# A change to a kernel

A Trainium2 kernel in Tile. Each change is traced through the code before it is run; then its result is given, and at the end why.

## The inputs

From the reference program:

~~~python
kernel_name = 'mk_perceiver_d1_seqx_r4_4cc269'
~~~

The reference program's inputs, by name, type and shape:

~~~text
x: float32 [8, 64, 512]
ctx_2048: float32 [8, 1601, 512]
L0_xattn_ln_w: float32 [512]
L0_xattn_ln_b: float32 [512]
L0_xattn_wq: float32 [2048, 512]
L0_xattn_wq_scale: float32 []
L0_xattn_q_in_scale: float32 [512]
L0_xattn_wqx: float32 [2048, 512]
L0_xattn_wqx_scale: float32 []
L0_xattn_qx_in_scale: float32 [512]
L0_xattn_wk: float32 [1024, 512]
L0_xattn_wk_scale: float32 []
L0_xattn_k_in_scale: float32 [512]
L0_xattn_wv: float32 [1024, 512]
L0_xattn_wv_scale: float32 []
L0_xattn_v_in_scale: float32 [512]
L0_xattn_w_kv_x: float32 [2048, 512]
L0_xattn_qln_w: float32 [128]
L0_xattn_qln_b: float32 [128]
L0_xattn_kln_w: float32 [128]
L0_xattn_kln_b: float32 [128]
L0_xattn_qxln_w: float32 [128]
L0_xattn_qxln_b: float32 [128]
L0_xattn_kxln_w: float32 [128]
L0_xattn_kxln_b: float32 [128]
L0_xattn_wproj: float32 [512, 4096]
L0_xattn_proj_w_scale: float32 []
L0_xattn_proj_in_scale: float32 []
L0_xattn_proj_smooth: float32 [4096]
L0_attn_w_qkv: float32 [512, 8192]
L0_attn_w_z: float32 [512, 4096]
L0_attn_w_b: float32 [512, 32]
L0_attn_w_a: float32 [512, 32]
L0_attn_conv_w: float32 [8192, 4]
L0_attn_dt_bias: float32 [32]
L0_attn_a_log: float32 [32]
L0_attn_norm_w: float32 [128]
L0_attn_w_out: float32 [4096, 512]
L0_ffn_gate_w: float32 [8, 512]
L0_ffn_w1: float32 [8, 1024, 512]
L0_ffn_w2: float32 [8, 512, 1024]
L0_ffn_w3: float32 [8, 1024, 512]
~~~

## The kernel

This version passes the check below. Parts that the changes do not touch are left out, as marked.

~~~python
import math
from contextlib import ExitStack
import concourse.bass as bass
import concourse.tile as tile
from concourse import mybir
from concourse.masks import make_identity
F32 = mybir.dt.float32
F16 = mybir.dt.float16
BF = mybir.dt.bfloat16
U16 = mybir.dt.uint16
AF = mybir.ActivationFunctionType
ALU = mybir.AluOpType
AX = mybir.AxisListType
PSUM = bass.MemoryType.PSUM
DRAM = bass.MemoryType.DRAM
B, S, H, G, D, SC = 8, 64, 512, 8, 128, 1601
NTOK = B * S
TCH = [(t, min(128, SC - t)) for t in range(0, SC, 128)]
NT = len(TCH)
KBLK = [(0, 404), (404, 404), (808, 404), (1212, 389)]
SCP = NT * 128
ISQ = 1.0 / math.sqrt(D)
WS = 64.0
PSC = 1024.0
class Kern:
    CAP = 192
    def __init__(self, nc, tc, I, out, dbg=None):
        self.nc, self.tc, self.I, self.out, self.dbg = nc, tc, I, out, dbg or {}
        self.uid = 0
    def t(self, pool, shape, dt, tag, bufs=None):
        self.uid += 1
        kw = {} if bufs is None else {"bufs": bufs}
        return pool.tile(shape, dt, tag=tag, name=f"{tag}_{self.uid}", **kw)
    def dump(self, name, ap, where=None):
        if name in self.dbg:
            d = self.dbg[name]
            self.nc.sync.dma_start(d if where is None else d[where], ap)
    def rsqrt(self, pool, src, shape, tag):
        o = self.t(pool, shape, F32, tag)
        n = 1
        for s in shape[1:]:
            n *= s
        if len(shape) == 2:
            e = self.mhalf[: shape[0], :n]
        else:
            e = self.mhalf[: shape[0], :n].rearrange("p (a b) -> p a b", a=shape[1])
        self.nc.gpsimd.tensor_tensor(o, src, e, ALU.pow)
        return o
    def consts(self, pool):
        nc = self.nc
        self.ident = self.t(pool, [128, 128], F32, "ident")
        make_identity(nc, self.ident)
        self.mhalf = self.t(pool, [128, 64], F32, "mhalf")
        nc.gpsimd.memset(self.mhalf, -0.5)
        self.ones = self.t(pool, [128, 1], F16, "ones16")
        nc.gpsimd.memset(self.ones, 1.0)
    def col(self, pool, name, n, tag):
        t = self.t(pool, [128, n], F32, tag)
        self.nc.scalar.dma_start(t, self.I[name])
        return t
    def bc(self, pool, name, n, tag):
        t = self.t(pool, [128, n], F32, tag)
        self.nc.scalar.dma_start(t, self.I[name].broadcast_to([128, n]))
        return t
    def layer_stats(self, sp, x, n, eps, tag, bias_scale=1.0):
        nc = self.nc
        st = self.t(sp, [128, n, 6], F32, tag + "st")
        mv = self.t(sp, [128, n, 2], F32, tag + "mv")
        for c in range(n):
            nc.vector.bn_stats(st[:, c, :], x[:, c, :])
        for c in range(n):
            nc.vector.bn_aggr(mv[:, c, :], st[:, c, :])
        ve = self.t(sp, [128, n], F32, tag + "ve")
        nc.vector.tensor_scalar(ve, mv[:, :, 1], 1.0, eps, ALU.mult, ALU.add)
        rs = self.rsqrt(sp, ve, [128, n], tag + "rs")
        return mv, rs
    def normalize(self, out, x, mv, rs, n):
        for c in range(n):
            self.nc.vector.tensor_scalar(
                out[:, c, :], x[:, c, :], mv[:, c, 0:1], rs[:, c : c + 1], ALU.subtract, ALU.mult
            )
    def fp8(self, pool, y, out, shape, tag):
        nc = self.nc
        nc.vector.tensor_scalar(y, y, -448.0, None, ALU.max)
        e = self.t(pool, shape, BF, tag + "e", bufs=1)
        nc.vector.tensor_scalar(e.bitcast(U16), y.bitcast(U16), 0x7F80, None, ALU.bitwise_and)
        m = self.t(pool, shape, F32, tag + "m", bufs=1)
        nc.vector.tensor_scalar(m, e, 2.0**-6, 1.5 * 2.0**20, ALU.max, ALU.mult)
        s = self.t(pool, shape, F32, tag + "s", bufs=1)
        nc.vector.tensor_tensor(s, y, m, ALU.add)
        nc.gpsimd.tensor_tensor(out, s, m, ALU.subtract)
    def phase_x(self):
        nc, tc, I = self.nc, self.tc, self.I
        GP = 2
        f2 = lambda x: x.rearrange("p a b -> p (a b)")
        with ExitStack() as c:
            P = lambda n, b, **k: c.enter_context(tc.tile_pool(name=n, bufs=b, **k))
            one, sm, wk, cx = P("xone", 1), P("xsm", 3), P("xwk", 2), P("xcx", 2)
            pk, psc, po = P("xpk", 2, space=PSUM), P("xpsc", 2, space=PSUM), P("xpo", 2, space=PSUM)
            pv, px = P("xpv", 1, space=PSUM), P("xpx", 1, space=PSUM)
            names = ("qx", "q", "k", "v")
            lw, lb = self.col(one, "L0_xattn_ln_w", 4, "lw"), self.col(one, "L0_xattn_ln_b", 4, "lb")
            isc = {n: self.col(one, f"L0_xattn_{n}_in_scale", 4, "isc" + n) for n in names}
            wsc = {n: self.bc(one, f"L0_xattn_w{n}_scale", 1, "wsc" + n) for n in names}
            lnw = {n: self.col(one, f"L0_xattn_{n}ln_w", 1, "lnw" + n) for n in ("qx", "q", "k", "kx")}
            lnb = {n: self.col(one, f"L0_xattn_{n}ln_b", 1, "lnb" + n) for n in ("qx", "q", "k", "kx")}
            rsm = self.col(one, "L0_xattn_proj_smooth", 32, "rsm")
            nc.vector.reciprocal(rsm, rsm)
            nc.vector.tensor_scalar(rsm, rsm, 1.0 / (PSC * WS), None, ALU.mult)
            kw, kb = lnw["kx"], lnb["kx"]
            kb2 = [self.t(one, [128, 1], F16, f"kb{i}") for i in range(2)]
            nc.scalar.copy(kb2[0], kb)
            nc.vector.tensor_tensor(kb2[1], kb, kb2[0], ALU.subtract)
            def split_kv(j):
                for ic in range(4):
                    st = self.t(wk, [128, 8, 128], F32, "s")
                    nc.sync.dma_start(
                        f2(st), I["L0_xattn_w_kv_x"][ic * 128 : (ic + 1) * 128, j * 1024 : (j + 1) * 1024]
                    )
                    if j == 0:
                        m = self.t(sm, [128, 8], F32, "wm")
                        nc.vector.tensor_reduce(m, st, AX.X, ALU.add)
                        nc.vector.tensor_scalar(m, m, 1.0 / 128, None, ALU.mult)
                        nc.vector.tensor_tensor(st, st, m.unsqueeze(2).broadcast_to([128, 8, 128]), ALU.subtract)
                    hl = [self.t(wk, [128, 8, 128], F16, f"P{i}", bufs=1) for i in range(2)]
                    nc.scalar.activation(hl[0], st, AF.Copy, scale=WS)
                    nc.vector.scalar_tensor_tensor(out=hl[1], in0=st, scalar=WS, in1=hl[0], op0=ALU.mult, op1=ALU.subtract)
                    for i in range(2):
                        nc.sync.dma_start(self.kvD[j, :, :, i, ic, :].rearrange("g p d -> p g d"), hl[i])
            def load_kv(j, g):
                w = self.t(cx, [128, 2, 4, 128], F16, "wkx" if j == 0 else "wvx")
                nc.sync.dma_start(w, self.kvD[j, g])
                return w
            xc = [self.t(wk, [128, 2, 512], F32, f"pT{i}") for i in range(2)]
            for k in range(4):
                nc.sync.dma_start(xc[k // 2][:, k % 2, :], I["x"][k * 128 : (k + 1) * 128, :])
            for _ in range(2):
                for i in range(2):
                    mv, rs = self.layer_stats(sm, xc[i], 2, 1e-5, "la")
                    self.normalize(xc[i], xc[i], mv, rs, 2)
            hT = [self.t(wk, [128, 2, 512], F32, f"pT{i}") for i in range(2)]
            for ic in range(4):
                p = self.t(po, [128, 4, 128], F32, "po")
                for k in range(4):
                    nc.tensor.transpose(p[:, k, :], xc[k // 2][:, k % 2, ic * 128 : (ic + 1) * 128], self.ident)
                nc.scalar.activation(
                    hT[ic // 2][:, ic % 2, :], f2(p), AF.Identity, scale=lw[:, ic : ic + 1], bias=lb[:, ic : ic + 1]
                )
            def quantize(name):
                rsc = self.t(sm, [128, 4], F32, "rsc")
                nc.vector.reciprocal(rsc, isc[name])
                xq = self.t(one, [128, 4, 512], F16, "xq" + name)
                for ic in range(4):
                    for o in (slice(0, 256), slice(256, 512)):
                        y = self.t(wk, [128, 256], BF, "ybf", bufs=1)
                        nc.vector.tensor_scalar(
                            y, hT[ic // 2][:, ic % 2, o], rsc[:, ic : ic + 1], 448.0, ALU.mult, ALU.min
                        )
                        self.fp8(wk, y, xq[:, ic, o], [128, 256], "fo")
                return xq
            def norm_heads(p, name, n, q):
                st, mv = self.t(sm, [128, 4, 6], F32, "lst"), self.t(sm, [128, 4, 2], F32, "lmv")
                for a in range(n):
                    nc.vector.bn_stats(st[:, a, :], p[:, a, :])
                for a in range(n):
                    nc.vector.bn_aggr(mv[:, a, :], st[:, a, :])
                ve, nm = self.t(sm, [128, 4], F32, "lve"), self.t(sm, [128, 4], F32, "lnm")
                for a, w in ((slice(0, n), wsc[name]),) if name != "qk" else ((slice(0, 2), wsc["q"]), (slice(2, 3), wsc["k"])):
                    nc.vector.tensor_scalar(ve[:, a], mv[:, a, 1], w, w, ALU.mult, ALU.mult)
                nc.vector.tensor_scalar(ve[:, :n], ve[:, :n], 1e-5, None, ALU.add)
                rs = self.rsqrt(sm, ve[:, :n], [128, n], "lrs")
                for a, w in ((slice(0, n), wsc[name]),) if name != "qk" else ((slice(0, 2), wsc["q"]), (slice(2, 3), wsc["k"])):
                    nc.vector.tensor_scalar(rs[:, a], rs[:, a], w, None, ALU.mult)
                nc.vector.scalar_tensor_tensor(out=nm[:, :n], in0=mv[:, :n, 0], scalar=-1.0, in1=rs, op0=ALU.mult, op1=ALU.mult)
                for a in range(n):
                    nc.scalar.activation(q[:, a, :], p[:, a, :], AF.Identity, scale=rs[:, a : a + 1], bias=nm[:, a : a + 1])
            def parts(w, l, wst, s):
                nc.scalar.activation(w, wst, AF.Identity, scale=s)
                nc.vector.scalar_tensor_tensor(out=l, in0=wst, scalar=s, in1=w, op0=ALU.mult, op1=ALU.subtract)
            def queries(ob, xq):
                W = [self.t(wk, [128, 4, 512], F16, f"w{i}", bufs=1) for i in range(2)]
                for o in (slice(0, 256), slice(256, 512)):
                    wst = self.t(wk, [128, 4, 256], F32, "wst", bufs=1)
                    nc.sync.dma_start(
                        wst, I["L0_xattn_wqx"][:, ob * 512 + o.start : ob * 512 + o.stop].rearrange("(c p) o -> p c o", p=128)
                    )
                    for ic in range(4):
                        parts(W[0][:, ic, o], W[1][:, ic, o], wst[:, ic, :], isc["qx"][:, ic : ic + 1])
                for k in range(4):
                    p = self.t(psc, [128, 4, 128], F32, "psc")
                    for ic in range(4):
                        for j in range(2):
                            nc.tensor.matmul(
                                f2(p), xq[:, ic, k * 128 : (k + 1) * 128], W[j][:, ic, :],
                                start=(ic == 0 and j == 0), stop=(ic == 3 and j == 1),
                            )
                    q = self.t(wk, [128, 4, 128], F32, "pT1")
                    norm_heads(p, "qx", 4, q)
                    p2 = self.t(po, [128, 4, 128], F32, "po")
                    for a in range(4):
                        nc.tensor.transpose(p2[:, a, :], q[:, a, :], self.ident)
                    n32 = self.t(wk, [128, 2, 4, 64], F32, "oT0")
                    nc.scalar.activation(
                        n32, p2.rearrange("p a (b s) -> p b a s", b=2), AF.Identity, scale=lnw["qx"], bias=lnb["qx"]
                    )
                    st = [self.t(wk, [128, 2, 4, 64], F16, f"sqk{i}", bufs=1) for i in range(2)]
                    nc.scalar.copy(st[0], n32)
                    nc.gpsimd.tensor_tensor(st[1], n32, st[0], ALU.subtract)
                    for i in range(2):
                        nc.sync.dma_start(
                            self.qxD[2 * k : 2 * k + 2, i, :, ob * 4 : ob * 4 + 4, :].rearrange("b d h s -> d b h s"), st[i]
                        )
            xq, GW = {}, {}
            def group_weights(g):
                W = [self.t(wk, [128, 4, 512], F16, f"w{i}", bufs=1) for i in range(2)]
                for n, o, m in (("q", 0, 256), ("k", 256, 128), ("v", 384, 128)):
                    wst = self.t(wk, [128, 4, 256], F32, "wst", bufs=1)
                    nc.sync.dma_start(
                        wst[:, :, :m], I[f"L0_xattn_w{n}"][:, g * m : (g + 1) * m].rearrange("(c p) o -> p c o", p=128)
                    )
                    for ic in range(4):
                        parts(W[0][:, ic, o : o + m], W[1][:, ic, o : o + m], wst[:, ic, :m], isc[n][:, ic : ic + 1])
                GW[g] = W
# ... lines 224 to 228 left out
            def attend(g, k):
                W = GW[g]
                p = self.t(px, [128, 4, 128], F32, "px")
                for n, o, m in (("q", 0, 2), ("k", 2, 1), ("v", 3, 1)):
                    for ic in range(4):
                        for j in range(2):
                            nc.tensor.matmul(
                                f2(p[:, o : o + m, :]), xq[n][:, ic, k * 128 : (k + 1) * 128], W[j][:, ic, o * 128 : (o + m) * 128],
                                start=(ic == 0 and j == 0), stop=(ic == 3 and j == 1),
                            )
                v = [self.t(wk, [128, 128], F16, f"sv{i}", bufs=1) for i in range(2)]
                nc.scalar.activation(v[0], p[:, 3, :], AF.Identity, scale=vsc)
                nc.vector.scalar_tensor_tensor(out=v[1], in0=p[:, 3, :], scalar=vsc, in1=v[0], op0=ALU.mult, op1=ALU.subtract)
                q = self.t(wk, [128, 3, 128], F32, "sq32", bufs=1)
                norm_heads(p, "qk", 3, q)
                yield
                p = self.t(px, [128, 3, 128], F32, "px")
                for a in range(3):
                    nc.tensor.transpose(p[:, a, :], q[:, a, :], self.ident)
                n32 = self.t(wk, [128, 3, 128], F32, "sq32", bufs=1)
                nc.scalar.activation(n32[:, 0:2, :], p[:, 0:2, :], AF.Identity, scale=lnw["q"], bias=lnb["q"])
                nc.scalar.activation(n32[:, 2, :], p[:, 2, :], AF.Identity, scale=lnw["k"], bias=lnb["k"])
# ... lines 251 to 280 left out
                yield
            cT, cN, qx = {}, {}, {}
            def load(b):
                hs, ls = [], []
                for ic in range(4):
                    h, l = self.t(cx, [128, SC], F16, "cTh", bufs=5), self.t(cx, [128, SC], F16, "cTl", bufs=5)
                    for t0, tn in ((0, 401), (401, 400), (801, 400), (1201, 400)):
                        st = self.t(cx, [128, 512], F32, "cst")[:, :tn]
                        ts = slice(t0, t0 + tn)
                        nc.sync.dma_start(st, I["ctxT"][b, ic * 128 : (ic + 1) * 128, ts])
                        nc.scalar.copy(h[:, ts], st)
                        nc.gpsimd.tensor_tensor(l[:, ts], st, h[:, ts], ALU.subtract)
                    hs.append(h)
                    ls.append(l)
                cT[b] = (hs, ls)
            def load_n(b):
                hs, ls = [], []
                for t0, tn in TCH:
                    st = self.t(cx, [128, 512], F32, "cst")
                    nc.sync.dma_start(st[:tn], I["ctx"][b, t0 : t0 + tn, :])
                    h, l = self.t(cx, [128, 512], F16, "cNh", bufs=14), self.t(cx, [128, 512], F16, "cNl", bufs=14)
                    nc.scalar.copy(h[:tn], st[:tn])
                    nc.gpsimd.tensor_tensor(l[:tn], st[:tn], h[:tn], ALU.subtract)
                    hs.append(h)
                    ls.append(l)
                cN[b] = (hs, ls)
            def load_q(b):
                qx[b] = self.t(cx, [128, 2, 16, 64], F16, "qx", bufs=1)
                nc.sync.dma_start(qx[b], self.qxD[b].rearrange("i d h s -> d i h s"))
            st = {}
            def stage_k(n):
                b, g = divmod(n, G)
                kh, kl = self.t(wk, [128, SC], F16, "kh", bufs=3), self.t(wk, [128, SC], F16, "kl", bufs=3)
                sqh, sql = self.t(wk, [128, SCP], F16, "sqh", bufs=1), self.t(wk, [128, SCP], F16, "sql", bufs=1)
                nc.gpsimd.memset(sqh[:, SC:], 0.0)
                nc.gpsimd.memset(sql[:, SC:], 0.0)
                w = load_kv(0, g)
                for t0, tn in KBLK:
                    p = self.t(pk, [128, 512], F32, "pk")[:, :tn]
                    ts = slice(t0, t0 + tn)
                    for ic in range(4):
                        self.mm3(p, [w[:, i, ic, :] for i in range(2)], [z[ic][:, ts] for z in cT[b]], ic == 0, ic == 3)
                    nc.scalar.activation(kh[:, ts], p, AF.Identity, scale=kw)
                    sq = self.t(wk, [128, 404], F32, "sq")[:, :tn]
                    nc.scalar.activation(sq, p, AF.Square, scale=1.0 / 16)
                    nc.vector.scalar_tensor_tensor(
                        out=kl[:, ts], in0=p, scalar=kw, in1=kh[:, ts], op0=ALU.mult, op1=ALU.subtract
                    )
                    nc.gpsimd.tensor_scalar(sqh[:, ts], sq, 1.0, 0.0, ALU.mult, ALU.add)
                    nc.gpsimd.tensor_tensor(sql[:, ts], sq, sqh[:, ts], ALU.subtract)
                st[n] = dict(kh=kh, kl=kl, sqh=sqh, sql=sql)
            def stage_v(n):
# ... lines 333 to 335 left out
                for j in range(NT):
                    for i, q in enumerate((z["sqh"], z["sql"])):
                        nc.tensor.matmul(p[:, j : j + 1], q[:, j * 128 : j * 128 + 128], self.ones, start=i == 0, stop=i == 1)
                q2 = qx[b][:, :, 2 * g : 2 * g + 2, :].rearrange("p i h s -> p i (h s)")
                for i, (a, x) in enumerate(((0, 0), (0, 1), (1, 0))):
                    nc.tensor.matmul(p[:, 15:16], q2[:, a, :], kb2[x], start=i == 0, stop=i == 2)
# ... lines 342 to 346 left out
            def stage_b(n):
                z = st[n]
                p = self.t(pv, [NT, 128], F32, "pv")
                nc.tensor.transpose(p, z["r"], self.ident)
                rr = self.t(sm, [NT, 128], F32, "rr")
                nc.vector.tensor_copy(rr, p)
                nc.sync.dma_start(self.rsD[n].rearrange("o (j p) -> (o j) p", j=NT), rr)
                rb = self.t(wk, [128, SCP], F32, "rb", bufs=1)
                nc.sync.dma_start(rb, self.rsD[n].broadcast_to([128, SCP]))
                z["rb"] = rb
            def stage_s(n):
                b, g = divmod(n, G)
                z = st[n]
                q2 = qx[b][:, :, 2 * g : 2 * g + 2, :].rearrange("p i h s -> p i (h s)")
                s = self.t(wk, [128, SC], F32, "s")
                mx = self.t(sm, [128, 4], F32, "mx")
                for k, (t0, tn) in enumerate(KBLK):
                    p = self.t(psc, [128, 512], F32, "psc")[:, :tn]
                    ts = slice(t0, t0 + tn)
                    for i, (a, x) in enumerate(((0, "kh"), (0, "kl"), (1, "kh"))):
                        nc.tensor.matmul(p, q2[:, a, :], z[x][:, ts], start=i == 0, stop=i == 2)
                    nc.vector.tensor_tensor_reduce(
                        out=s[:, ts], in0=p, in1=z["rb"][:, ts], scale=1.0, scalar=-3e38, op0=ALU.mult, op1=ALU.max,
                        accum_out=mx[:, k : k + 1],
                    )
                m = self.t(sm, [128, 1], F32, "m")
                nc.vector.tensor_reduce(m, mx, AX.X, ALU.max)
                nc.vector.tensor_tensor(m, m, z["cq"], ALU.add)
                nb = self.t(sm, [128, 1], F32, "nb")
                nc.vector.tensor_scalar(nb, m, z["cq"], -ISQ, ALU.subtract, ALU.mult)
                su = self.t(sm, [128, 1], F32, "su")
                nc.scalar.activation(s, s, AF.Exp, bias=nb, scale=ISQ, accum_out=su)
                nc.vector.reciprocal(su, su)
                nc.vector.tensor_scalar(su, su, PSC, None, ALU.mult)
                P2 = [self.t(wk, [128, SCP], F16, f"P{i}", bufs=1) for i in range(2)]
                for x in P2:
                    nc.gpsimd.memset(x[:, SC:], 0.0)
                nc.vector.tensor_scalar(P2[0][:, :SC], s, su, None, ALU.mult)
                nc.vector.scalar_tensor_tensor(
                    out=P2[1][:, :SC], in0=s, scalar=su, in1=P2[0][:, :SC], op0=ALU.mult, op1=ALU.subtract
                )
                gi = n % GP
                if gi == 0:
                    pT[n // GP] = [self.t(wk, [128, NT, GP, 128], F16, f"pT{i}") for i in range(2)]
                for i in range(2):
                    nc.sync.dma_start_transpose(pT[n // GP][i][:, :, gi, :], P2[i])
                del st[n]
            pT = {}
            def stage_o(j):
                b, g0 = divmod(j * GP, G)
                d = pT.pop(j)
                oT = [self.t(wk, [128, 4, GP, 128], F16, f"oT{i}") for i in range(2)]
                w = [load_kv(1, g0 + gi) for gi in range(GP)]
                for ic in range(4):
                    p = self.t(po, [128, GP, 128], F32, "po")
                    cs = slice(ic * 128, ic * 128 + 128)
                    for k, (t0, tn) in enumerate(TCH):
                        self.mm3(p, [z[k][:tn, cs] for z in cN[b]], [z[:tn, k] for z in d], k == 0, k == NT - 1)
                    nc.scalar.copy(oT[0][:, ic], p)
                    nc.vector.tensor_tensor(oT[1][:, ic], p, oT[0][:, ic], ALU.subtract)
                p = self.t(po, [128, GP, 128], F32, "po")
                for gi in range(GP):
                    for ic in range(4):
                        self.mm3(p[:, gi, :], [w[gi][:, i, ic, :] for i in range(2)], [z[:, ic, gi, :] for z in oT], ic == 0, ic == 3)
                self.quant_out(wk, p, 2 * GP, rsm[:, 16 + 2 * g0 : 16 + 2 * g0 + 2 * GP], b, 16 + 2 * g0)
            split_kv(0)
            load(0)
            xqx = quantize("qx")
            for ob in range(4):
                queries(ob, xqx)
            split_kv(1)
            load_n(0)
            for m in ("q", "k", "v"):
                xq[m] = quantize(m)
            NN = B * G
            items = [(g, k) for g in range(G) for k in range(4)]
            todo = []
            for g, k in items:
                todo.append((g, k))
            gen = None
            nsteps, total = 0, 4 * len(items)
            for n in range(NN + 5):
                if n < NN:
                    stage_k(n)
                if n - 1 in range(0, NN, G):
                    load_q((n - 1) // G)
                if 0 <= n - 1 < NN:
                    stage_v(n - 1)
                if n % G == 2 and n // G + 1 < B:
                    load(n // G + 1)
                    load_n(n // G + 1)
                if 0 <= n - 2 < NN:
                    stage_s(n - 2)
                if n >= 4 and (n - 4) % GP == GP - 1:
                    stage_o((n - 4) // GP)
                if 0 <= n - 1 < NN:
                    stage_b(n - 1)
                while n >= 3 and nsteps < total and nsteps < (n - 2) * total / 56:
                    if gen is None:
                        g, k = todo.pop(0)
                        if k == 0:
                            group_weights(g)
                        gen = attend(g, k)
                    next(gen, None)
                    nsteps += 1
                    if nsteps % 4 == 0:
                        next(gen, None)
                        gen = None
    def quant_out(self, pool, po, nh, rsm, b, h0):
        nc = self.nc
        y32 = self.t(pool, [128, 4, 64], F32, "y32", bufs=1)
        pv = po.rearrange("p a (h s) -> p a h s", s=64)
        r = rsm.unsqueeze(1).broadcast_to([128, 2, 2]) if nh == 2 else rsm.rearrange("p (a h) -> p a h", a=2)
        nc.vector.tensor_tensor(
            y32.rearrange("p (a h) s -> p a h s", a=2), pv, r.unsqueeze(3).broadcast_to([128, 2, 2, 64]), ALU.mult
        )
        y = self.t(pool, [128, 4, 64], BF, "ybf", bufs=1)
        nc.vector.tensor_scalar(y, y32, 448.0, None, ALU.min)
        cq = self.t(pool, [128, 4, 64], F16, "cq")
        self.fp8(pool, y, cq, [128, 4, 64], "fo")
        if nh == 2:
            self.nc.sync.dma_start(self.cqD[:, b : b + 2, h0 : h0 + 2, :], cq.rearrange("p (b h) s -> p b h s", b=2))
        else:
            nc.sync.dma_start(self.cqD[:, b, h0 : h0 + nh, :], cq)
    def wblock(self, pool, src, scale, tag="wb", tagw=None, stb=1):
        nc = self.nc
        st = self.t(pool, [128, 4, 512], F32, tag + "s", bufs=stb)
        nc.sync.dma_start(st, src.rearrange("(c p) o -> p c o", p=128))
        tagw = tagw or tag
        h, l = self.t(pool, [128, 4, 512], F16, tagw + "h"), self.t(pool, [128, 4, 512], F16, tagw + "l")
        nc.scalar.activation(h, st, AF.Copy if isinstance(scale, float) else AF.Identity, scale=scale)
        nc.vector.scalar_tensor_tensor(out=l, in0=st, scalar=scale, in1=h, op0=ALU.mult, op1=ALU.subtract)
        return h, l
    def split(self, hi, lo, src, scale=1.0, eng=None):
        nc = self.nc
        if scale == 1.0:
            nc.scalar.copy(hi, src)
            (eng or nc.vector).tensor_tensor(lo, src, hi, ALU.subtract)
        else:
            nc.scalar.activation(hi, src, AF.Copy, scale=scale)
            (eng or nc.vector).scalar_tensor_tensor(out=lo, in0=src, scalar=scale, in1=hi, op0=ALU.mult, op1=ALU.subtract)
    def mm3(self, p, A, Bm, first=True, last=True):
        for n, (a, b) in enumerate(((0, 0), (0, 1), (1, 0))):
            self.nc.tensor.matmul(p, A[a], Bm[b], start=first and n == 0, stop=last and n == 2)
    def ln_T(self, sm, one, pt, x, tag, keep=None, htag=None):
        mv, rs = self.layer_stats(sm, x, 4, 1e-5, tag)
        h = self.t(one, [128, 4, 512], F32, htag or tag + "h", bufs=1)
        self.normalize(h, x, mv, rs, 4)
        hT = [self.t(keep or one, [128, 4, 512], F16, f"{tag}T{i}") for i in range(2)]
        for ic in range(4):
            p = self.t(pt, [128, 4, 128], F32, "pt")
            for k in range(4):
                self.nc.tensor.transpose(p[:, k, :], h[:, k, ic * 128 : (ic + 1) * 128], self.ident)
            self.split(hT[0][:, ic, :], hT[1][:, ic, :], p.rearrange("p a b -> p (a b)"))
        return hT
    def phase_proj(self, x1):
        nc, I = self.nc, self.I
        with ExitStack() as c:
            P = lambda n, b, **k: c.enter_context(self.tc.tile_pool(name=n, bufs=b, **k))
            one, w, ps = P("pjone", 1), P("pjw", 2), P("pjps", 4, space=PSUM)
            cq = self.t(one, [128, 32, 512], F16, "cqs")
            for b in range(B):
                (nc.sync if b % 2 else nc.scalar).dma_start(cq[:, :, b * 64 : (b + 1) * 64], self.cqD[:, b])
            x = self.t(one, [128, 4, 512], F32, "x")
            nc.scalar.dma_start(x, I["x"].rearrange("(k p) d -> p k d", p=128))
# ... lines 512 to 517 left out
            for blk in range(8):
                W = self.wblock(w, I["L0_xattn_wproj"][blk * 512 : (blk + 1) * 512, :], 1.0)
                for j in range(4):
                    hd = blk * 4 + j
                    for k in range(4):
                        for i in range(2):
                            nc.tensor.matmul(
                                acc[k], cq[:, hd, k * 128 : k * 128 + 128], W[i][:, j, :],
                                start=hd == 0 and i == 0, stop=hd == 31 and i == 1,
                            )
            for k in range(4):
# ... lines 529 to 532 left out
    def phase_g(self, x1):
        nc, tc, I = self.nc, self.tc, self.I
        CK, CQ, CV, CT = 256.0, 4096.0, 64.0, 64.0
        CM = CQ / CK
        CR = 16.0
        CO = 64.0
        f2 = lambda x: x.rearrange("p a b -> p (a b)")
        with ExitStack() as c:
            P = lambda n, b, **k: c.enter_context(tc.tile_pool(name=n, bufs=b, **k))
# ... lines 542 to 571 left out
            W0 = self.wblock(w, I["L0_attn_w_qkv"][:, 2048:2560], WS)
            hT = self.ln_T(sm, wk, pt, x1, "gl", one, htag="dc")
            wab = self.t(wk, [128, 4, 64], F32, "gz")
            nc.sync.dma_start(wab[:, :, 0:32], I["L0_attn_w_a"].rearrange("(c p) o -> p c o", p=128))
# ... lines 576 to 579 left out
            for k in range(4):
                for ic in range(4):
                    ks = slice(k * 128, k * 128 + 128)
                    self.mm3(pab[:, k, :], [h[:, ic, ks] for h in hT], [w[:, ic, :] for w in wab2], ic == 0, ic == 3)
            T4 = lambda pool, tag, b=None: self.t(pool, [128, 4, 32], F32, tag, b)
            bc4 = lambda x: x.unsqueeze(1).broadcast_to([128, 4, 32])
# ... lines 586 to 591 left out
            nc.vector.tensor_scalar(beta, th, 0.5, 0.5, ALU.mult, ALU.add)
            nc.vector.scalar_tensor_tensor(out=na, in0=a, scalar=-1.0, in1=a, op0=ALU.mult, op1=ALU.min)
            nc.scalar.activation(na, na, AF.Exp)
            nc.scalar.activation(na, na, AF.Ln, bias=1.0)
# ... lines 596 to 615 left out
            def chunk(W, j, ch):
                p = self.t(pl, [128, 8, 64], F32, "pl")
                js = slice(j * 128, j * 128 + 128)
                for ic in range(4):
                    self.mm3(p.rearrange("p b t -> p (b t)"), [x[:, ic, js] for x in W], [h[:, ic, :] for h in hT], ic == 0, ic == 3)
                ac = self.t(wk, [128, 8, 64], F32, "ac", bufs=3)
                nc.scalar.activation(ac, p, AF.Identity, scale=cw[:, ch, 3:4])
# ... lines 623 to 630 left out
            def a_kq(q):
                z = G4[q]
                z["kq"] = [self.t(wk, [128, 4, 2, 512], F16, f"kq{i}", bufs=1) for i in range(2)]
                for y, (kind, cs) in enumerate((("k", CK), ("q", CQ))):
                    W = W0
                    if q + y > 0:
                        W = self.wblock(w, I["L0_attn_w_qkv"][:, (4 - 4 * y + q) * 512 : (5 - 4 * y + q) * 512], WS)
# ... lines 638 to 651 left out
                    if kind == "k":
# ... lines 653 to 661 left out
                        nc.vector.tensor_scalar(z["sr"], z["sr"], CR / (CT * CM), None, ALU.mult)
                    else:
                        z["ef"] = self.t(sm, [128, 4, 4], F32, "ef")
                        nc.vector.tensor_scalar(z["ef"], ss, 1e-6 * D * (CR * CV / CO) ** 2, None, ALU.mult)
            def a_v(q):
                z = G4[q]
                z["vb"] = []
                for hb in range(2):
                    W = self.wblock(w, I["L0_attn_w_qkv"][:, (8 + 2 * q + hb) * 512 : (9 + 2 * q + hb) * 512], WS)
# ... lines 671 to 680 left out
            def a_z(q):
                for hb in range(2):
                    W = self.wblock(w, I["L0_attn_w_z"][:, (2 * q + hb) * 512 : (2 * q + hb + 1) * 512], WS)
                    for k in range(4):
                        p = self.t(pl, [128, 512], F32, "pl")
                        for ic in range(4):
                            self.mm3(p, [h[:, ic, k * 128 : k * 128 + 128] for h in hT], [x[:, ic, :] for x in W], ic == 0, ic == 3)
                        gz = self.t(wk, [128, 512], F32, "gz")
                        nc.scalar.activation(gz, p, AF.Silu, scale=1.0 / WS)
                        nc.sync.dma_start(self.gzD[k, :, (2 * q + hb) * 512 : (2 * q + hb + 1) * 512], gz)
                        yield
# ... lines 692 to 704 left out
            def decay2(q):
                z = G4[q]
                for k in range(4):
                    d = z["dc"][:, k]
                    nc.gpsimd.tensor_tensor(
                        d, d, z["br"][:, k].rearrange("p h v -> p (h v)").unsqueeze(2).broadcast_to([128, 8, 64]), ALU.mult
                    )
            def stage_b(q, k):
                z = G4[q]
                kq = z["kq"]
                p = self.t(pb, [128, 4, 2, 64], F32, "pb")
                for kh in range(4):
                    for b2 in range(2):
                        ts = slice((2 * k + b2) * 64, (2 * k + b2) * 64 + 64)
                        self.mm3(p[b2 * 64 : b2 * 64 + 64, kh], [x[:, kh, 0, ts] for x in kq], [x[:, kh, :, ts] for x in kq])
                d = z["dc"][:, k].rearrange("p (h v) i -> p h v i", v=2)
                S32, M32 = self.t(wk, [128, 8, 64], F32, "S32"), self.t(wk, [128, 8, 64], F32, "M32")
                for y, x in enumerate((S32, M32)):
                    nc.vector.tensor_tensor(
                        x.rearrange("p (h v) i -> p h v i", v=2), p[:, :, y, :].unsqueeze(2).broadcast_to([128, 4, 2, 64]), d, ALU.mult
                    )
                for b2 in range(2):
                    for x in range(2):
                        r0 = b2 * 64 + x * 32
                        n = k * 4 + b2 * 2 + x
                        nc.sync.dma_start(
                            self.sD[q, n * 8 : n * 8 + 8].rearrange("h a i -> a h i"), S32[r0 : r0 + 32, :, x * 32 : x * 32 + 32]
                        )
                S2 = z["S", k] = self.t(wk, [128, 2, 8, 64], F16, "S2", bufs=5)
                M2 = z["M", k] = self.t(wk, [128, 2, 8, 64], F16, "M2", bufs=5)
                self.split(S2[:, 0], S2[:, 1], S32, CT)
                self.split(M2[:, 0], M2[:, 1], M32, 1.0, nc.gpsimd)
                if q == 1 and k == 1:
                    self.dump("S32", S32)
                    self.dump("M32", M32)
            def stage_c(q):
                SM = self.t(wk, [128, 32, 32], F32, "SM", bufs=1)
                nc.sync.dma_start(SM, self.sD[q])
                eng = nc.gpsimd
                X = self.t(wk, [128, 32, 32], F32, "X", bufs=1)
# ... lines 745 to 763 left out
            def stage_d(q, k):
                z = G4[q]
                n = q * 4 + k
                T, R = Tt[n % 2], Rb[n % 2]
                S2, M2 = z["S", k], z["M", k]
                U = self.t(wk, [128, 2, 8, 32], F16, "U")
# ... lines 770 to 821 left out
                for hb in range(2):
                    p = self.t(*((pl, [128, 4, 128], F32, "pl") if q == 3 else (pm, [128, 4, 128], F32, "pm")))
                    po.append(p)
                    vb = z["vb"][hb]
# ... lines 826 to 858 left out
            def w_out(q):
                G4[q]["wo"] = [
                    self.wblock(w, I["L0_attn_w_out"][(2 * q + i) * 512 : (2 * q + i + 1) * 512, :], nw, "wb", tagw="wo")
                    for i in range(2)
                ]
            def weave(*seqs):
                seqs = [list(s) for s in seqs]
                pos = [0] * len(seqs)
                while True:
                    best = None
                    for i, s in enumerate(seqs):
# ... lines 870 to 877 left out
            def steps(gen, n):
                return [lambda: next(gen, None)] * n
            def pipe(q):
                gens = [stage_d(q, k) for k in range(4)]
                out = []
                lag = 1 if q == 3 else 2
                for s in range(5 + lag * 3):
                    for k in range(4):
                        if 0 <= s - lag * k < 5:
                            out.append(lambda g=gens[k]: next(g, None))
                return out
# ... lines 889 to 891 left out
            for q in range(5):
# ... lines 893 to 905 left out
                if q < 4:
                    weave(steps(a_v(q), 9), steps(a_kq(q + 1), 9) if q < 3 else [])
                if q < 3:
                    decay2(q + 1)
            self.dump("x2", x1)
    def phase_m(self, x2):
        nc, tc, I = self.nc, self.tc, self.I
        E, CAP, FAR = 8, self.CAP, 10000
        CT = [(t, min(128, CAP - t)) for t in range(0, CAP, 128)]
        with ExitStack() as c:
            P = lambda n, b, **k: c.enter_context(tc.tile_pool(name=n, bufs=b, **k))
            keep = P("mkeep", 1)
            ov = self.t(keep, [128, 4, 8], F32, "ov")
            cnt = self.t(keep, [1, 1], mybir.dt.int32, "cnt")
            hT = [self.t(keep, [128, 4, 512], F16, f"mlT{i}") for i in range(2)]
            with ExitStack() as c2:
                self.experts(c2, x2, keep, hT, ov, cnt, CAP, CT, FAR)
            for k in range(4):
                nc.sync.dma_start(self.out[k * 128 : (k + 1) * 128, :], x2[:, k, :])
            most = nc.values_load(cnt, min_val=0, max_val=NTOK)
            with tc.If(most > CAP):
                with ExitStack() as c2:
                    self.dense(c2, x2, hT, ov)
                for k in range(4):
                    nc.sync.dma_start(self.out[k * 128 : (k + 1) * 128, :], x2[:, k, :])
    def experts(self, c, x2, keep, hT, ov, cnt, CAP, CT, FAR):
        nc, tc, I = self.nc, self.tc, self.I
        E = 8
        f2 = lambda x: x.rearrange("p a b -> p (a b)")
        P = lambda n, b, **k: c.enter_context(tc.tile_pool(name=n, bufs=b, **k))
        one, sm, w, wk = P("mone", 1), P("msm", 2), P("mw", 3), P("mwk", 2)
        pa, py, pt = P("mpa", 2, space=PSUM), P("mpy", 2, space=PSUM), P("mpt", 2, space=PSUM)
        def weights(e):
            r = {}
            for n in ("w1", "w3"):
                r[n] = [self.wblock(w, I["L0_ffn_" + n][e, :, fb * 512 : (fb + 1) * 512], WS, "wb", n, 3) for fb in range(2)]
            r["w2"] = [self.wblock(w, I["L0_ffn_w2"][e, fb * 512 : (fb + 1) * 512, :], WS, "wb", "w2", 3) for fb in range(2)]
            return r
        W = {0: weights(0)}
# ... lines 945 to 950 left out
        for ic in range(4):
            p = self.t(pt, [128, 4, 128], F32, "pt")
            for k in range(4):
                nc.tensor.transpose(p[:, k, :], h[:, k, ic * 128 : (ic + 1) * 128], self.ident)
            self.split(hT[0][:, ic, :], hT[1][:, ic, :], f2(p))
        gw = self.t(one, [128, 4, 8], F32, "gw")
        nc.sync.dma_start(gw, I["L0_ffn_gate_w"].rearrange("(c p) e -> p c e", p=128))
# ... lines 958 to 971 left out
        for k in range(4):
            for ic in range(4):
                self.mm3(p[:, k, :], [x[:, ic, k * 128 : k * 128 + 128] for x in hT], [g[:, ic, :] for g in gw2], ic == 0, ic == 3)
        pr = self.t(one, [128, 4, 8], F32, "pr")
        t4 = lambda tag: self.t(one, [128, 4], F32, tag)
# ... lines 977 to 1009 left out
        for k in range(4):
            for j in range(k + 1):
                nc.tensor.matmul(pp[:, k, :], tri if j == k else on, ms[:, j, :], start=j == 0, stop=j == k)
        slot = self.t(one, [128, 4, 8], F32, "slot")
        nc.vector.scalar_tensor_tensor(out=slot, in0=ms, scalar=-float(FAR), in1=pp, op0=ALU.mult, op1=ALU.add)
# ... lines 1015 to 1021 left out
        OT = self.t(one, [128, E, 8, 128], F16, "OT")
        Y = [self.t(one, [128, E, len(CT), 512], F16, f"Y{i}") for i in range(2)]
        def gather(e):
            O = self.t(wk, [128, 4, 256], F16, "O")
# ... lines 1026 to 1048 left out
        for e in range(E):
# ... lines 1050 to 1052 left out
            for f in range(0, 8, 2):
# ... lines 1054 to 1063 left out
                self.split(hh[0][:, f : f + 2, :], hh[1][:, f : f + 2, :], s32, 1.0, nc.gpsimd)
                if f == 0 and e + 1 < E:
                    W[e + 1] = weights(e + 1)
                if f == 2 and e + 1 < E:
                    g = gather(e + 1)
            for j, (c0, cn) in enumerate(CT):
                p = self.t(py, [128, 512], F32, "py")
                for f in range(8):
                    self.mm3(p[:cn], [x[:, f, c0 : c0 + cn] for x in hh], [x[:, f % 4, :] for x in We["w2"][f // 4]], f == 0, f == 7)
                yh, yl = Y[0][:cn, e, j, :], Y[1][:cn, e, j, :]
                s = ws[:cn, j : j + 1]
                nc.scalar.activation(yh, p[:cn], AF.Identity, scale=s)
                nc.vector.scalar_tensor_tensor(out=yl, in0=p[:cn], scalar=s, in1=yh, op0=ALU.mult, op1=ALU.subtract)
        for k in range(4):
            p = self.t(py, [128, 512], F32, "py")
            n = 0
            for e in range(E):
                for j, (c0, cn) in enumerate(CT):
                    for i in range(2):
                        nc.tensor.matmul(
                            p, OT[:cn, e, 2 * k + j, :], Y[i][:cn, e, j, :], start=n == 0, stop=n == 2 * E * len(CT) - 1
                        )
                        n += 1
            nc.vector.scalar_tensor_tensor(out=x2[:, k, :], in0=p, scalar=1.0 / WS, in1=x2[:, k, :], op0=ALU.mult, op1=ALU.add)
    def dense(self, c, x2, hT, ov):
        nc, tc, I = self.nc, self.tc, self.I
        P = lambda n, b, **k: c.enter_context(tc.tile_pool(name=n, bufs=b, **k))
        w, wk = P("dw", 2), P("dwk", 2)
        pa, py = P("dpa", 2, space=PSUM), P("dpy", 2, space=PSUM)
        nc.vector.tensor_scalar(ov, ov, 1.0 / WS, None, ALU.mult)
        for e in range(8):
            hh = [self.t(wk, [128, 8, 512], F16, f"hh{i}") for i in range(2)]
            for fb in range(2):
                W1 = self.wblock(w, I["L0_ffn_w1"][e, :, fb * 512 : (fb + 1) * 512], WS, "wa")
                W3 = self.wblock(w, I["L0_ffn_w3"][e, :, fb * 512 : (fb + 1) * 512], WS, "wc")
                for j in range(4):
                    js = slice(j * 128, j * 128 + 128)
                    pp = []
                    for n, W in ((0, W1), (1, W3)):
                        p = self.t(pa, [128, 512], F32, f"pa{n}")
                        for ic in range(4):
                            self.mm3(p, [x[:, ic, js] for x in W], [h[:, ic, :] for h in hT], ic == 0, ic == 3)
                        pp.append(p)
                    s32 = self.t(wk, [128, 512], F32, "s32")
                    nc.scalar.activation(s32, pp[0], AF.Silu, scale=1.0 / WS)
                    nc.vector.tensor_tensor(s32, s32, pp[1], ALU.mult)
                    self.split(hh[0][:, fb * 4 + j, :], hh[1][:, fb * 4 + j, :], s32)
            W2 = [self.wblock(w, I["L0_ffn_w2"][e, fb * 512 : (fb + 1) * 512, :], WS, "wd") for fb in range(2)]
            for k in range(4):
                p = self.t(py, [128, 512], F32, "py")
                for f in range(8):
                    self.mm3(
                        p, [x[:, f, k * 128 : k * 128 + 128] for x in hh], [x[:, f % 4, :] for x in W2[f // 4]], f == 0, f == 7
                    )
                nc.vector.scalar_tensor_tensor(
                    out=x2[:, k, :], in0=p, scalar=ov[:, k, e : e + 1], in1=x2[:, k, :], op0=ALU.mult, op1=ALU.add
                )
def build(nc, tc, I, out, dbg=None, phases="x0 x1 pj gd mo"):
    k = Kern(nc, tc, I, out, dbg)
    with ExitStack() as c:
        top = c.enter_context(tc.tile_pool(name="const", bufs=1))
        dr = c.enter_context(tc.tile_pool(name="dram", bufs=1, space=DRAM))
        k.consts(top)
        k.qxD = k.t(dr, [8, 2, 128, 16, 64], F16, "qxD")
        k.cqD = k.t(dr, [128, 8, 32, 64], F16, "cqD")
        k.kvD = k.t(dr, [2, G, 128, 2, 4, 128], F16, "kvD")
        k.rsD = k.t(dr, [B * G, 1, SCP], F32, "rsD")
        k.grD = k.t(dr, [4, 2, 1, 4, 8, 64], F32, "grD")
        k.gzD = k.t(dr, [4, 128, 4096], F32, "gzD")
        k.sD = k.t(dr, [4, 128, 32, 32], F32, "sD")
        k.xD = k.t(dr, [4, 2, 16, 2, 8, 1024], F16, "xD")
        if "x1" in phases:
            k.phase_x()
        if "qxD" in k.dbg:
            nc.sync.dma_start(k.dbg["qxD"], k.qxD)
            nc.sync.dma_start(k.dbg["cqD"], k.cqD if "x1" in phases else k.cqD[:, :, :16, :])
        res = c.enter_context(tc.tile_pool(name="res", bufs=1))
        x1 = k.t(res, [128, 4, 512], F32, "x1")
        if "pj" in phases:
            k.phase_proj(x1)
        elif "x1in" in I:
            nc.sync.dma_start(x1, I["x1in"].rearrange("(k p) d -> p k d", p=128))
        if "gd" in phases:
            k.phase_g(x1)
        if "mo" in phases:
            k.phase_m(x1)
def layout(inp):
    import numpy as np
    a = {n: np.asarray(v) for n, v in inp.items()}
    r = {}
    r["x"] = a["x"].reshape(512, 512)
    r["ctx"] = a["ctx_2048"]
    r["ctxT"] = a["ctx_2048"].transpose(0, 2, 1)
    X = "L0_xattn_"
    for n in ("ln_w", "ln_b"):
        r[X + n] = a[X + n].reshape(4, 128).T
    for n in ("q", "qx", "k", "v"):
        r[f"{X}w{n}"] = a[f"{X}w{n}"].T
        r[f"{X}w{n}_scale"] = a[f"{X}w{n}_scale"].reshape(1, 1)
        r[f"{X}{n}_in_scale"] = a[f"{X}{n}_in_scale"].reshape(4, 128).T
    for n in ("q", "qx", "k", "kx"):
        for s in "wb":
            r[f"{X}{n}ln_{s}"] = a[f"{X}{n}ln_{s}"].reshape(128, 1)
    r[X + "w_kv_x"] = a[X + "w_kv_x"].T
    r[X + "wproj"] = a[X + "wproj"].T
    r[X + "proj_smooth"] = a[X + "proj_smooth"].reshape(32, 128).T
    for n in ("proj_w_scale", "proj_in_scale"):
        r[X + n] = a[X + n].reshape(1, 1)
    A = "L0_attn_"
    for n in ("w_qkv", "w_z", "w_b", "w_a", "w_out"):
        r[A + n] = a[A + n]
    r[A + "conv_w"] = a[A + "conv_w"].reshape(64, 128, 4).transpose(1, 0, 2)
    for n in ("dt_bias", "a_log"):
        r[A + n] = a[A + n].reshape(1, -1)
    r[A + "norm_w"] = a[A + "norm_w"].reshape(128, 1)
    r["L0_ffn_gate_w"] = a["L0_ffn_gate_w"].T
    for n in ("w1", "w2", "w3"):
        r["L0_ffn_" + n] = a["L0_ffn_" + n].transpose(0, 2, 1)
    return {n: np.ascontiguousarray(v) for n, v in r.items()}
def kernel(**inputs):
    import numpy as np
    import concourse.bacc as bacc
    from concourse.bass_utils import run_bass_kernel_spmd
    arrays = layout(inputs)
    nc = bacc.Bacc("TRN2", target_bir_lowering=False, num_devices=1)
    I = {
        n: nc.dram_tensor(f"in_{n}", a.shape, mybir.dt.from_np(a.dtype), kind="ExternalInput").ap()
        for n, a in arrays.items()
    }
    out = nc.dram_tensor("out", (NTOK, H), F32, kind="ExternalOutput").ap()
# ... lines 1194 to 1198 left out
~~~

## The check

Each version is built for the chip and then run in the instruction-level simulator with its race detector on. The run must end, and the outputs must be finite and agree with the reference within bounds. A version can fail by a data race, a semaphore race, a deadlock, NaN or inf, wrong values, a read of memory that it has not written, or a refusal by the build. The simulator fills memory that was never written with NaN and refuses most reads of bytes that still belong to an earlier tile. Tile gives a tile its slot at its first write; tiles of one tag take their slots in the order in which the code first writes them, while other ready work may be reordered; a deadlock over slots is found when the kernel is built.

## Change 1, to the kernel above

~~~diff
--- before.py
+++ after.py
@@ -146,16 +146,18 @@
                 nc.scalar.activation(
                     hT[ic // 2][:, ic % 2, :], f2(p), AF.Identity, scale=lw[:, ic : ic + 1], bias=lb[:, ic : ic + 1]
                 )
-            def quantize(name):
+                nc.sync.dma_start(self.hTD[:, ic, :], hT[ic // 2][:, ic % 2, :])
+            def quantize(name, src=None):
                 rsc = self.t(sm, [128, 4], F32, "rsc")
                 nc.vector.reciprocal(rsc, isc[name])
                 xq = self.t(one, [128, 4, 512], F16, "xq" + name)
                 for ic in range(4):
+                    h = src[ic // 2][:, ic % 2, :] if src else self.t(cx, [128, 512], F32, "cst")
+                    if not src:
+                        nc.sync.dma_start(h, self.hTD[:, ic, :])
                     for o in (slice(0, 256), slice(256, 512)):
                         y = self.t(wk, [128, 256], BF, "ybf", bufs=1)
-                        nc.vector.tensor_scalar(
-                            y, hT[ic // 2][:, ic % 2, o], rsc[:, ic : ic + 1], 448.0, ALU.mult, ALU.min
-                        )
+                        nc.vector.tensor_scalar(y, h[:, o], rsc[:, ic : ic + 1], 448.0, ALU.mult, ALU.min)
                         self.fp8(wk, y, xq[:, ic, o], [128, 256], "fo")
                 return xq
             def norm_heads(p, name, n, q):
@@ -411,13 +413,9 @@
                 self.quant_out(wk, p, 2 * GP, rsm[:, 16 + 2 * g0 : 16 + 2 * g0 + 2 * GP], b, 16 + 2 * g0)
             split_kv(0)
             load(0)
-            xqx = quantize("qx")
+            xqx = quantize("qx", hT)
             for ob in range(4):
                 queries(ob, xqx)
-            split_kv(1)
-            load_n(0)
-            for m in ("q", "k", "v"):
-                xq[m] = quantize(m)
             NN = B * G
             items = [(g, k) for g in range(G) for k in range(4)]
             todo = []
@@ -428,6 +426,9 @@
             for n in range(NN + 5):
                 if n < NN:
                     stage_k(n)
+                if n == 0:
+                    split_kv(1)
+                    load_n(0)
                 if n - 1 in range(0, NN, G):
                     load_q((n - 1) // G)
                 if 0 <= n - 1 < NN:
@@ -441,7 +442,10 @@
                     stage_o((n - 4) // GP)
                 if 0 <= n - 1 < NN:
                     stage_b(n - 1)
-                while n >= 3 and nsteps < total and nsteps < (n - 2) * total / 56:
+                if n == 3:
+                    for m in ("q", "k", "v"):
+                        xq[m] = quantize(m)
+                while n >= 4 and nsteps < total and nsteps < (n - 3) * total / 55:
                     if gen is None:
                         g, k = todo.pop(0)
                         if k == 0:
@@ -1127,6 +1131,7 @@
         k.qxD = k.t(dr, [8, 2, 128, 16, 64], F16, "qxD")
         k.cqD = k.t(dr, [128, 8, 32, 64], F16, "cqD")
         k.kvD = k.t(dr, [2, G, 128, 2, 4, 128], F16, "kvD")
+        k.hTD = k.t(dr, [128, 4, 512], F32, "hTD")
         k.rsD = k.t(dr, [B * G, 1, SCP], F32, "rsD")
         k.grD = k.t(dr, [4, 2, 1, 4, 8, 64], F32, "grD")
         k.gzD = k.t(dr, [4, 128, 4096], F32, "gzD")
~~~

### Trace

1. Hunks in order.
- Hunk 1: each `hT` slice is stored to a new DRAM tile `hTD`. `quantize` gains `src`; without it, each `ic` reloads `hTD[:, ic, :]` into a new tile of tag `cst` (pool `cx`, bufs 2).
- Hunk 2: `quantize("qx", hT)`; `split_kv(1)`, `load_n(0)` and the q/k/v quantizes leave the prologue.
- Hunk 3: `split_kv(1)` and `load_n(0)` run at n == 0, after `stage_k(0)`. Tags `s`, `P0`, `P1`, `cst`, `cNh`, `cNl`, and `kvD[1]`.
- Hunk 4: q/k/v quantizes run at n == 3; the `attend` pacing becomes `n >= 4`, `(n - 3) * total / 55`. Tags `rsc`, `xqq`, `xqk`, `xqv`, `ybf`, `foe`, `fom`, `fos`, `cst`.
- Hunk 5: `hTD` declared as [128, 4, 512] F32 in pool `dram`.

2. `hTD` writer and readers. Is every byte written before the first read? The store `nc.sync.dma_start(self.hTD[:, ic, :], hT[ic // 2][:, ic % 2, :])` sits in the `ic` loop, ic = 0..3, after the activation that writes that slice. Source and destination are both [128, 512] F32, SBUF to DRAM, no cast, on the sync queue. The reads `nc.sync.dma_start(h, self.hTD[:, ic, :])` cover the same four slices. The Trainium skill, "DMA: Bandwidth & Descriptors", warns that sharing a queue does not order a read after an earlier DMA write. `hTD` is a pool tile, `k.t(dr, ...)`, so Tile tracks the read-after-write and places the completion wait. It is created in `build` before `k.phase_x()`.

3. `if src`. `src` is the Python list `hT` of two tiles, true; `None` is false. With `src`, `h[:, o]` names the same bytes as the old `hT[ic // 2][:, ic % 2, o]`. Without it, `h` is a full [128, 512] tile and `h[:, o]` is 256 columns, matching `y`. The values are an exact F32 round trip.

4. Tags `pT0`, `pT1` (bufs 2). Order of writes for `pT1`: `xc[1]`, `hT[1]`, then sixteen `q` tiles in `queries`, then `pT[0][1]` in `stage_s(0)` at n = 2. Does anything still read `hT` after n = 2, holding a slot that a later tile needs? The late quantizes read `hTD`, not `hT`. The last readers of `hT` are the stores and `quantize("qx", hT)`, all traced before `queries`. So `hT` is released earlier than before, and the `q` tiles have two slots.

5. `split_kv(1)` after `stage_k(0)`. `stage_k(0)` calls `load_kv(0, g)`, which reads `kvD[0, 0]`, written by `split_kv(0)` in the prologue. `kvD[1]` is first read by `load_kv(1, g0 + gi)` in `stage_o`, whose condition `n >= 4 and (n - 4) % GP == GP - 1` first holds at n = 5. The write at n = 0 comes earlier in trace order. Its `s` tiles (four, bufs 2) and `P0`/`P1` tiles (bufs 1) precede those of `stage_s(0)` at n = 2; each is released by its own activation, subtract and store, which need no later tile.

6. `load_n(0)` after `stage_k(0)`. `stage_k` reads `cT[b]` only. `cN[0]` is first read by `stage_o(0)` at n = 5. `load_n(0)` takes 13 of 14 `cNh` slots and 13 of 14 `cNl` slots, all free, so its `cst` tiles drain. The printed lines of `stage_v` read `sqh`, `sql`, `qx`, `kb2`; its remaining lines are left out.

7. Tag `cst` at n = 2. `n % G == 2 and n // G + 1 < B` calls `load(1)` and `load_n(1)`. `cTh`, `cTl` have `bufs=5`, and batch 0 holds four each. ic = 0 of `load(1)` takes the fifth slot; its four `cst` tiles (call them 1 to 4) drain. ic = 1 needs a batch 0 slot. Every `stage_k(n)` for n = 0..7 reads `z[ic][:, ts] for z in cT[b]` for all ic, so no batch 0 slot is released until `stage_k(7)` has run. `cst` tiles 5 and 6 are written by their DMAs, and their reader `nc.scalar.copy(h[:, ts], st)` waits for the slot. Both `cst` slots are then held until `stage_k(7)`.

8. In the passing version, the later `cst` users are the rest of `load(1)`, `load_n(1)` and later loads. `stage_k(3..7)` needs none of them, so ready work moves past the blocked copies and the slots clear. The change adds twelve `cst` tiles at n = 3: `self.t(cx, [128, 512], F32, "cst")`. Tiles of one tag are first written in code order, so these come after all 16 tiles of `load(1)` and all 13 of `load_n(1)`. `load_n(1)` has one free `cNh` slot (14 − 13); its second chunk waits for `cN[0]`, whose last reader is `stage_o(3)` (j·2 = 6, 7), traced at n − 4 = 7, n = 11. So the late quantizes cannot get their first `h` before `stage_k(7)` and `stage_o(3)` complete.

9. Does `stage_k(7)` or `stage_o` need anything that the blocked quantize comes ahead of? `quantize` writes `y = self.t(wk, [128, 256], BF, "ybf", bufs=1)` from `h`, and `fp8` writes `foe`, `fom`, `fos` with `bufs=1` in `wk`. `quant_out(wk, ...)` writes `self.t(pool, [128, 4, 64], BF, "ybf", bufs=1)` and calls `self.fp8(pool, y, cq, [128, 4, 64], "fo")`: the same pool and tags. The 24 `ybf` tiles of n = 3 are traced before the `ybf` of `stage_o(0)` at n = 5. So `stage_o(0)`'s `ybf` write waits for the quantizes.

10. Does a stalled `quant_out` stall the matmuls that release `cN[0]`? In `stage_o(0)`, `y32` (bufs 1) is written from `po`, which releases that PSUM tile; its reader, the `ybf` write, is blocked, so `y32` stays held. `stage_o(1)` at n = 7 runs its four `po` tiles and its final `po`, whose reader needs `y32`: one of two `po` slots stays held. `stage_o(2)` at n = 9 cycles four tiles through the remaining slot, then its final `po` holds that slot as well. `stage_o(3)` at n = 11 has no `po` slot for ic = 0, so its `mm3` over `cN[0]` never runs.

11. The cycle: `stage_o(3)` waits on `po`; `po` waits on `y32`; `y32` waits on `ybf` of `stage_o(0)`; that waits on the quantize's `ybf` tiles; they wait on `h` of tag `cst`; that waits behind the `cst` tiles of `load_n(1)`; those wait on `cNh`/`cNl` slots; those wait on `stage_o(3)`. In numbers: chunk 0 of `load_n(1)` drains, chunks 1 and 2 hold both `cst` slots. Every link is a slot or a same-tag write order, so no schedule avoids it. `attend` uses of these tags lie in lines left out and could only add waits.

12. Pacing. total = 128. At n = 4 the bound is 128/55 = 2.33, three steps, after `xq` is filled at n = 3, so `xq[n]` exists. At n = 58 the bound is 128, and the loop runs to n = 68, so all 32 items are traced.

13. Space. SBUF and PSUM gain no tag and no larger shape; `cst` is already [128, 512] F32. DRAM gains 1 MiB.

14. Forecast. The data flow through `hTD`, `kvD[1]` and `cN[0]` is ordered and fully written, and the pacing completes. The one fault found is the slot cycle of steps 8 to 11, which holds on every schedule. It is expected to be found as a deadlock over slots when the kernel is built, before any value is computed.

Verdict before the run: it deadlocks (chance of passing: 7 in 100).

### Result

The version deadlocked.

~~~text
DeadlockException: Deadlock detected!
Tile wst_1095_4743 (needed by I-4744, InstDMACopy from kernel.py::220) is waiting for a slot of tag 'wst' of pool 'xwk' (bufs=1); all of that tag's slots are held by wst_1094_4733.
Tile w0_1092_4731 (needed by I-4735, InstActivation from kernel.py::180) is waiting for a slot of tag 'w0' of pool 'xwk' (bufs=1); all of that tag's slots are held by w0_686_2498.
Tile cNh_457_1773 (needed by I-1775, InstTensorCopy from kernel.py::304) is waiting for a slot of tag 'cNh' of pool 'xcx' (bufs=14); all of that tag's slots are held by cNh_353_1368, cNh_356_1374, cNh_359_1380, cNh_362_1386, cNh_365_1392, cNh_368_1398, cNh_371_1404, cNh_374_1410, cNh_377_1416, cNh_380_1422, cNh_383_1428, cNh_386_1434, cNh_389_1440, cNh_454_1767.
Tile cst_462_1783 (needed by I-1784, InstDMACopy from kernel.py::302) is waiting for a slot of tag 'cst' of pool 'xcx' (bufs=2); all of that tag's slots are held by cst_456_1771, cst_459_1777.
Tile qx_1441_6882 (needed by I-6883, InstDMACopy from kernel.py::311) is waiting for a slot of tag 'qx' of pool 'xcx' (bufs=1); all of that tag's slots are held by qx_937_4014.
Tile wvx_1240_5624 (needed by I-5625, InstDMACopy from kernel.py::132) is waiting for a slot of tag 'wvx' of pool 'xcx' (bufs=2); all of that tag's slots are held by wvx_1136_4975, wvx_1137_4977.
Tile po_1138_4979 (needed by I-4980, InstMatmult from kernel.py::494) is waiting for a slot of tag 'po' of pool 'xpo' (bufs=2); all of that tag's slots are held by po_850_3600, po_961_4265.
Tile P0_1236_5614 (needed by I-5616, InstMemset from kernel.py::385) is waiting for a slot of tag 'P0' of pool 'xwk' (bufs=1); all of that tag's slots are held by P0_1188_5381.
Tile P1_1237_5615 (needed by I-5617, InstMemset from kernel.py::385) is waiting for a slot of tag 'P1' of pool 'xwk' (bufs=1); all of that tag's slots are held by P1_1189_5382.
[cut]
~~~

## Trying a fix

Steps 7 to 11 found it: cst_456 and cst_459 are held behind cNh_457, cst_462 waits, and po_850 and po_961 block po_1138; the message is cut. The q/k/v reloads must take their `cst` slots before `load(1)`; moving them there needs no new space.

~~~diff
--- before.py
+++ after.py
@@ -434,4 +434,7 @@
                 if 0 <= n - 1 < NN:
                     stage_v(n - 1)
+                if n == 2:
+                    for m in ("q", "k", "v"):
+                        xq[m] = quantize(m)
                 if n % G == 2 and n // G + 1 < B:
                     load(n // G + 1)
@@ -443,7 +446,4 @@
                 if 0 <= n - 1 < NN:
                     stage_b(n - 1)
-                if n == 3:
-                    for m in ("q", "k", "v"):
-                        xq[m] = quantize(m)
                 while n >= 4 and nsteps < total and nsteps < (n - 3) * total / 55:
                     if gen is None:
~~~

The twelve reloads now follow only the `cst` tiles of `load(0)` and `load_n(0)`, all of which drain, so the q/k/v quantizes finish without `stage_o(3)` and free `ybf` for `stage_o(0)`. No tag or byte is added. `xq` is still filled before `attend` starts at n = 4. The remaining risk is a second cycle through the left-out lines of `attend`, whose start stays one iteration later than in the passing version; it looks small. Chance of passing: 88 in 100.

The patched version passed the check.

The pass confirms that moving the reloads clears the cycle. It was not run on a chip.

The patch cures the fault for the check. It gives up one iteration of the delay: the quantizes now come at n = 2, ahead of `load(1)` and `stage_s(0)`.

"must take their `cst` slots before `load(1)`" is too strong: at n = 3, a staging tile of tag `wst`, free between `queries` and `group_weights(0)`, is another, untried place.

## Why change 1 failed

The deciding rule is Tile's: tiles of one tag are first written in the order in which the code writes them. A reload of tag `cst` therefore cannot pass the tiles of a prefetch traced before it, even when those are parked.

The passing kernel has the same wait of `load_n(1)` on `cNh`. There all quantizes ran in the prologue from `hT`, so no `ybf` write of a quantize waited for a `cst` tile, and `stage_o` could run and release `cN[0]`.

On a chip. The build stops while the instructions are being ordered, so no program exists and nothing reaches a chip.

The trace in hindsight. Steps 8 to 11 decided it: step 8 placed the new tiles behind `load_n(1)`, and steps 9 and 10 led back to `stage_o(3)`. Steps 8 to 10 hold, and so does the cycle of step 11. Its sentence "Every link is a slot or a same-tag write order" is too strong: the quantize's `ybf` write waits for `h` because it reads `h`, which is a data dependency. No schedule avoids that link either.

The message also shows that `load(1)` drained, so the stall of step 7 clears by itself. Steps 10 and 11 rested partly on left-out `attend` lines for who holds `y32`, and no `y32` or `ybf` line is printed before the cut. Step 6 left part of `stage_v` unseen. The patched version's pass supports steps 2, 3 and 12; the failing version's values were not run.

To carry over. When a moved block borrows an existing pool tag for staging, check whether earlier tiles of that tag are parked behind a prefetch that waits for a later stage. Then follow the block's other tags, those with `bufs=1` first, to see whether that later stage queues behind them.
